# A change to a kernel

A Trainium2 kernel in raw Bass. Each change is traced through the code before it is run; then its result is given, and at the end why.

## The inputs

From the reference program:

~~~python
kernel_name = 'mk_gnn_resnorm_d1_gnn_r16_0762b3'
~~~

The reference program's inputs, by name, type and shape:

~~~text
x: float32 [512, 768]
src: int32 [16896]
dst: int32 [16896]
L0_gnn_W1: float32 [768, 6144]
L0_gnn_a_src1: float32 [8, 768]
L0_gnn_a_dst1: float32 [8, 768]
L0_gnn_b1: float32 [6144]
L0_gnn_W2: float32 [6144, 768]
L0_gnn_a_src2: float32 [1, 768]
L0_gnn_a_dst2: float32 [1, 768]
L0_gnn_b2: float32 [768]
~~~

## The kernel

This version passes the check below. Parts that the changes do not touch are left out, as marked.

~~~python
import concourse.bass as bass
from concourse import mybir
# ... lines 3 to 9 stand in the diff
    HALF = D // 2
    EJ = E // 128
    GROUPS = [27, 27, 26, 26, 26]
    STARTS = [sum(GROUPS[:g]) for g in range(len(GROUPS) + 1)]
    OHR = 11
    FIELD = 4096
# ... lines 16 to 36 stand in the diff
    def on_act(j):
# ... lines 38 to 41 left out
    with ctx:
        def sem(name):
            return ctx.enter_context(nc.semaphore(name))
        def sb(name, shape, dt, where=ctx):
            return where.enter_context(nc.sbuf_tensor(name, shape, dt))
# ... lines 47 to 58 stand in the diff
        idn = sb("idn", [128, 128], f32)
        oner = sb("oner", [128, 2], f32r)
        b1s = sb("b1s", [128, H * FT], f32)
# ... lines 62 to 68 left out
        with ExitStack() as c1:
            W1h = sb("W1h", [128, FT, D], f32r, c1)
            W1l = sb("W1l", [128, FT, D], f32r, c1)
        c2 = ctx.enter_context(ExitStack())
        xr = sb("xr", [128, NT, D], f32, c2)
        res = sb("res", [128, NT, D], f32, c2)
# ... lines 75 to 84 left out
        with ExitStack() as c3:
# ... lines 86 to 94 left out
            ioi = sb("ioi", [128, N], i32, c3)
            iof = sb("iof", [128, N], f16, c3)
# ... lines 97 to 104 stand in the diff
        y2 = sb("y2", [128, N], f32)
        gh = sb("gh", [128, FT, N], f32r)
        gl = sb("gl", [128, FT, N], f32r)
        ys = [L[:, 0, :], L[:, 1, :], y2[:, :]]
# ... lines 109 to 138 stand in the diff
            return (s_ohsa, ACT_J.index(j) + 1) if on_act(j) else (s_ohsd, DVE_J.index(j) + 1)
        def Pl_value(h, t):
            if h == 0:
                return (s_Pd, t // 2 + 1) if t % 2 else (s_Pl, t // 2 + 1)
            return s_Pl, 2 + 4 * (h - 1) + t + 1
# ... lines 144 to 152 stand in the diff
                return s_h32, 8 * h + n + 1
            if kind == "as":
                return s_amx, NT * h + NT
            if kind == "r2":
                return s_L, NT * (h + n) + NT
            if kind == "r1":
                return s_lk, NT * (h + n) + NT
            if kind == "den":
                return s_rb0, h + 1
            if kind == "A":
                return s_y, FT * h + n + 1
            return s_dn0, h + 1
# ... lines 165 to 184 stand in the diff
            def load_abc(h):
                if h > 1:
# ... lines 187 to 200 stand in the diff
                    load_raw("w2", h - 1, k)
# ... lines 202 to 220 left out
        def scalar_program(e):
# ... lines 222 to 232 left out
                e.activation(ohs[:, r, :], dist[:, z, :], ACT.Relu, bias=wf[:, j:j + 1], scale=nwf[:, j:j + 1]).then_inc(s_ohsa, 1)
# ... lines 234 to 278 stand in the diff
                            e.wait_ge(s_as02, h + 1)
                            for s, v in free:
# ... lines 281 to 290 left out
            def high_sum(h):
                s, v = sum_value(h)
                e.wait_ge(s, v)
                if h:
                    e.wait_ge(s_C, FT * (h - 1) + 1)
                e.copy(gh[:, 0, :], L[:, 0, :] if h else y2[:, :]).then_inc(s_smh, 1)
# ... lines 297 to 313 left out
            e.mul(nuf[:, :], uf[:, :], -1.0).then_inc(s_nu, 1)
            e.mul(nwf[:, :], wf[:, :], -1.0).then_inc(s_nu, 1)
            for j in range(OHR):
# ... lines 317 to 369 stand in the diff
                    high_w2(h - 1, 5)
                    scores(h, h, 0, NT, ring_bank("r2", h, 0), (gl_value(h - 1, FT - 1), (s_g, FT * h)), 3 * h + 2)
# ... lines 372 to 374 left out
                    high_sum(h)
                for c in range(FT):
# ... lines 377 to 385 stand in the diff
                high_g(h, FT - 1)
            high_w2(H - 1, 4)
# ... lines 388 to 418 left out
        def vector_program(e):
            def one_hot(j):
# ... lines 421 to 425 left out
                    e.wait_ge(s_hist, 2 * (j - OHR) + 2)
# ... lines 427 to 439 stand in the diff
                    if n and (h < H or t or not i):
                        e.wait_ge(s_asd, n if h < H else n - 1 if t else n)
                    e.tensor_tensor_reduce(
                        out=(junk2 if h == H and i else junk)[:, :], in0=get, in1=a_ap[:, i, :], op0=ALU.mult, op1=ALU.add,
                        scale=1.0, scalar=0.0, accum_out=asd[:, h % 2, i, t:t + 1]).then_inc(s_asd, 1)
# ... lines 445 to 453 stand in the diff
                n = 2 * h if h < H else 2 * H + lo
# ... lines 455 to 473 left out
            def scores(h, n, lo, hi, b1k, bc):
                d0, d1 = 128 * lo, 128 * hi
# ... lines 476 to 492 left out
            def low_P(n, t, d0, d1):
                e.wait_ge(s_Ph, NT * n + t + 1)
                e.tensor_tensor(Pl[:, t, d0:d1], L[:, t, d0:d1], Ph[:, t, d0:d1].bitcast(f32), ALU.subtract).then_inc(s_Pd, 1)
            def low_sum(h):
                e.wait_ge(s_smh, h + 1)
                e.tensor_tensor(gl[:, 0, :], L[:, 0, :] if h else y2[:, :], gh[:, 0, :].bitcast(f32), ALU.subtract).then_inc(s_sml, 1)
            def reciprocals(h, bank):
                e.wait_ge(s_den, h + 1)
                e.tensor_scalar(rb[:, :], bank[:, :], EPS, None, ALU.add).then_inc(s_rb0, 1)
                e.wait_ge(s_rb0, h + 1)
                e.reciprocal(rb[:, :], rb[:, :]).then_inc(s_rb, 1)
            def scale_A(h, c):
                m = FT * h + c
# ... lines 506 to 515 stand in the diff
                yt, et = ys[c % NY], exs[c % 2]
                e.wait_ge(s_ex, m + 1)
                e.tensor_scalar(et, et, 1.0, 1.0, ALU.min, ALU.subtract).then_inc(s_em, 1)
                e.wait_ge(s_em, m + 1)
                e.scalar_tensor_tensor(out=yt, in0=yt, scalar=b1s[:, m:m + 1], in1=et, op0=ALU.add, op1=ALU.max).then_inc(s_g, 1)
# ... lines 521 to 526 stand in the diff
            e.tensor_copy(df[:, :], di[:, :]).then_inc(s_key, 1)
            e.wait_ge(s_src, 16)
            e.tensor_scalar(up[:, :], si[:, :], 256.0, 1.0, ALU.is_ge, ALU.mult).then_inc(s_key, 1)
            e.wait_ge(s_key, 2)
            e.scalar_tensor_tensor(out=uf[:, :], in0=up[:, :], scalar=-256.0, in1=si[:, :], op0=ALU.mult, op1=ALU.add).then_inc(s_key, 1)
            e.tensor_scalar(wf[:, :], up[:, :], float(FIELD - 1), 1.0, ALU.mult, ALU.add).then_inc(s_key, 1)
# ... lines 533 to 562 stand in the diff
            low_sum(0)
            low_P(0, 1, 0, N)
# ... lines 565 to 607 stand in the diff
                e.tensor_tensor(xr[:, t, :], xr[:, t, :], b2b[:, :], ALU.add).then_inc(s_xb, 1)
# ... lines 609 to 629 left out
            for part, bank in ((0, O[3]), (1, ring_bank("r1", H, 1))):
                d0, d1 = 256 * part, 256 * part + 256
# ... lines 632 to 634 left out
            def tail_denom(part):
                lo = 2 * part
# ... lines 637 to 643 left out
            def residual(d, i):
                ob, lo, hi = D_pieces(d)[i]
# ... lines 646 to 653 left out
            def stats(d, i):
                lo, hi = D_pieces(d)[i][1:]
# ... lines 656 to 661 left out
            for d in range(NT):
# ... lines 663 to 676 left out
                if d < NT - 1:
                    e.scalar_tensor_tensor(
                        out=rs[:, d, 0:1], in0=mv[:, d, 0:1], scalar=-1.0, in1=rs[:, d, 1:2], op0=ALU.mult, op1=ALU.mult).then_inc(s_nm, 1)
                else:
# ... lines 681 to 695 stand in the diff
                e.tensor_tensor(W1l[:, k, :], Wr[:, n, :], W1h[:, k, :].bitcast(f32), ALU.subtract).then_inc(s_w1l, 1)
            def low_w2(h, k):
                n, _ = raw_slot("w2", h, k)
                m = FT * h + k
                e.wait_ge(s_w2h, m + 1)
                e.tensor_tensor(W2l[:, m % N2, :], Wr[:, n, :], W2h[:, m % N2, :].bitcast(f32), ALU.subtract).then_inc(s_w2l, 1)
# ... lines 702 to 710 stand in the diff
                        e.wait_ge(*low(a))
                        e.wait_ge(*low(b))
                    else:
                        e.wait_ge(s_sm, 3 * n + 2)
                    e.tensor_tensor(L[:, a, d0:d1], L[:, a, d0:d1], L[:, b, d0:d1], ALU.add).then_inc(s_sm, 1)
# ... lines 716 to 718 left out
            e.affine_select(
                out=idn[:, :], in_=idn[:, :], compare_op=ALU.not_equal, fill=1.0, base=0,
# ... lines 721 to 758 stand in the diff
                low_w2(H - 1, k)
            e.wait_ge(s_B, 8 * H)
            e.memset(epc[:, :], LN_EPS).then_inc(s_eps, 1)
            for t in range(NT):
                e.wait_ge(s_hh, NT * H + t + 1)
                e.tensor_tensor(hl[:, t, :], res[:, t, :], hh[:, t, :].bitcast(f32), ALU.subtract).then_inc(s_hl8, 1)
            for part in range(2):
# ... lines 766 to 777 stand in the diff
                    if between and f == 3:
                        between()
                    if t == 0 and c == 0:
                        e.wait_ge(s_w1h, FT * h + f + 1)
# ... lines 782 to 794 stand in the diff
                r = j % OHR
                if j == STARTS[g] and g > 1:
                    e.wait_ge(s_ji, 2 * (g - 2) + 2)
# ... lines 798 to 806 left out
            def sources(h, ready):
                bank = take("as", h, 0)
                e.wait_ge(s_asd, ready)
                broadcast(bank, asd[:, h % 2, 0, :], range(NT))
            def targets(h, lo, hi, banks, ready):
                e.wait_ge(s_r12, ready)
                for i, bank in zip((1, 0), banks):
# ... lines 814 to 831 stand in the diff
                        e.wait_ge(s_Ph, NT * h + t + 1)
                    e.matmul(bank[:, :], hh[:, t, cs], Ph[:, t, :], start=t == 0, stop=False)
                    if c == 0:
                        e.wait_ge(*Pl_value(h, t))
                    e.matmul(bank[:, :], hh[:, t, cs], Pl[:, t, :], start=False, stop=False)
                    if c == 0:
# ... lines 838 to 849 stand in the diff
                    elif p == 1:
                        e.wait_ge(s_w2l, m + 1)
                    else:
# ... lines 853 to 897 stand in the diff
                stage_C(H - 1, c)
# ... lines 899 to 905 left out
            def stage_D(d, t, i):
                ob, lo, hi = D_pieces(d)[i]
# ... lines 908 to 923 left out
                if t == NT - 1:
# ... lines 925 to 931 stand in the diff
# ... lines 932 to 972 left out
~~~

## The check

Each version is built for the chip and then run in the instruction-level simulator with its race detector on. The run must end, and the outputs must be finite and agree with the reference within bounds. A version can fail by a data race, a semaphore race, a deadlock, NaN or inf, wrong values, a read of memory that it has not written, or a refusal by the build. The simulator fills memory that was never written with NaN and refuses most reads of bytes that still belong to an earlier tile.

## Change 1, to the kernel above

~~~diff
--- before.py
+++ after.py
@@ -3,7 +3,7 @@
 from contextlib import ExitStack
 def gat_resnorm_kernel(nc, x, xT, src, dst, W1, as1, ad1, b1c, W2, as2, ad2, b2, out):
     f32, f32r, bf16 = mybir.dt.float32, mybir.dt.float32r, mybir.dt.bfloat16
-    i32, f16 = mybir.dt.int32, mybir.dt.float16
+    i32, u16, f16 = mybir.dt.int32, mybir.dt.uint16, mybir.dt.float16
     ALU, ACT = mybir.AluOpType, mybir.ActivationFunctionType
     N, D, H, E = 512, 768, 8, 16896
     NT, FT = N // 128, D // 128
@@ -16,21 +16,22 @@
     SLOPE, EPS, LN_EPS, BIG = 0.2, 1e-16, 1e-5, 1e30
     NR, N2, NY, LASTC = 5, 4, 3, 3
     EV, DE = 4, 12
-    B_AT = [54 + 6 * i for i in range(8)]
-    W_AT = [97 + 4 * i for i in range(6)]
-    LOADS = [key for k in range(FT) for key in (("x", 0, k), ("w1", 0, k))]
-    LOADS += [("w1", 1, k) for k in range(FT)] + [("w2", 0, k) for k in range(FT)] + [("w1", 2, k) for k in range(FT)]
-    for h in range(2, H):
+    EARLY = 3
+    X_AT = [11 + 7 * k for k in range(6)]
+    B_AT = [46 + 4 * i for i in range(8)] + [82 + 5 * i for i in range(8)]
+    LOADS = [("w1", 0, k) for k in range(FT - 1)]
+    LOADS += [("w1", h, k) for h in (1, 2) for k in range(FT)] + [("w2", 0, k) for k in range(FT)]
+    LOADS += [("w1", 3, k) for k in range(FT)] + [("w2", 1, k) for k in range(FT)]
+    for h in range(EARLY, H):
         LOADS += [("w2", h - 1, k) for k in range(FT)]
         LOADS += [("w1", h + 1, k) for k in range(FT) if h + 1 < H]
     LOADS += [("w2", H - 1, k) for k in range(FT)]
     LOAD_AT = {key: i for i, key in enumerate(LOADS)}
     def raw_slot(*key):
         return LOAD_AT[key] % NR, 16 * (LOAD_AT[key] // NR + 1)
-    RING = [("B", 0, n) for n in range(8)] + [("B", 1, 0), ("B", 1, 1), ("B", 1, 2), ("as", 0, 0), ("B", 1, 3)]
-    RING += [("r2", 0, 0), ("r1", 0, 0)] + [("A", 0, c) for c in range(FT)]
+    RING = [("B", h, n) for h in range(EARLY) for n in range(8)] + [("A", 0, 4), ("A", 0, 5)]
     for h in range(1, H):
-        RING += [("B", h, n) for n in range(8) if h > 1]
+        RING += [("B", h, n) for n in range(8) if h >= EARLY]
         RING += [("as", h, 0), ("r2", h, 0), ("r1", h, 0), ("den", h, 0)] + [("A", h, c) for c in range(FT)]
     RING += [("as", H, 0), ("r2", H, 1), ("r1", H, 1), ("tail", 0, 0), ("tail", 1, 0)]
     RING_AT = {use: i for i, use in enumerate(RING)}
@@ -47,12 +48,16 @@
         xTh = sb("xTh", [128, FT, N], f32r)
         xTl = sb("xTl", [128, FT, N], f32r)
         CT = sb("CT", [128, NT, N], f32)
+        with ExitStack() as c4:
+            Wx = sb("Wx", [128, D], f32, c4)
         Mk = sb("Mk", [128, NT, N], bf16)
         Wr = sb("Wr", [128, NR, D], f32)
         W2h = sb("W2h", [128, N2, D], f32r)
         W2l = sb("W2l", [128, N2, D], f32r)
         h32 = sb("h32", [128, 2, D], f32)
         hh = sb("hh", [128, NT, D], f32r)
+        with ExitStack() as c5:
+            xin = sb("xin", [128, FT, N], f32, c5)
         hl = sb("hl", [128, NT, D], f32r)
         abc = sb("abc", [128, 2, 2, D], f32)
         rb = sb("rb", [128, N], f32)
@@ -97,8 +102,6 @@
             ohd = sb("ohd", [128, OHR, N], bf16, c3)
             ohs = sb("ohs", [128, OHR, 256], bf16, c3)
             ji = sb("ji", [128, 2, 2, N], i32, c3)
-            jf = sb("jf", [128, 2, 2, N], i32, c3)
-            cnt = sb("cnt", [128, 2, 2, N], i32, c3)
         L = sb("L", [128, NT, N], f32)
         Ph = sb("Ph", [128, NT, N], f32r)
         Pl = sb("Pl", [128, NT, N], f32r)
@@ -109,30 +112,34 @@
         exs = [L[:, 2, :], L[:, 3, :]]
         O = [ctx.enter_context(nc.psum_tensor(f"O{i}", [128, 512], f32)) for i in range(6)]
         R = [ctx.enter_context(nc.psum_tensor(f"R{i}", [128, 512], f32)) for i in range(2)]
+        OWN = {("as", 0, 0): O[4], ("r2", 0, 0): O[0], ("r1", 0, 0): O[1], ("den", 0, 0): O[5],
+               ("A", 0, 0): O[2], ("A", 0, 1): O[3], ("A", 0, 2): O[0], ("A", 0, 3): O[1]}
         def ring_bank(*use):
-            return R[RING_AT[use] % 2]
+            return OWN[use] if use in OWN else R[RING_AT[use] % 2]
+        hs = nc.dram_tensor("h_rows", (2, NT, 128, D), f32, kind="Internal").ap()
         def Ocols(t):
             return [(O[t][:, 0:512], 0, 512), (O[4 + t // 2][:, 256 * (t % 2):256 * (t % 2) + 256], 512, 768)]
         def D_pieces(d):
             return [(O[d][:, 0:512], 0, 512), (O[4 + d % 2][:, 0:256], 512, 768)]
         PIECES = [[(0, *Ocols(0)[1]), (1, *Ocols(1)[1])], [(0, *Ocols(0)[0])], [(1, *Ocols(1)[0])],
                   [(2, *Ocols(2)[1]), (3, *Ocols(3)[1])], [(2, *Ocols(2)[0])], [(3, *Ocols(3)[0])]]
-        held = [h32[:, 0, :], h32[:, 1, :], res[:, 2, :], res[:, 3, :]]
         outv = out.rearrange("(t p) f -> p t f", p=128)
         s_src, s_dst, s_b1, s_out = sem("s_src"), sem("s_dst"), sem("s_b1"), sem("s_out")
         s_wr = [sem(f"s_wr{i}") for i in range(NR)]
+        s_xin, s_wx = [sem(f"s_xin{k}") for k in range(FT)], sem("s_wx")
+        s_sto, s_rel = [sem("s_sto0"), sem("s_sto1")], [sem("s_rel0"), sem("s_rel1")]
         s_abc = [sem(f"s_abc{i}") for i in range(4)]
         s_xr, s_b2, s_a2 = sem("s_xr"), sem("s_b2"), [sem("s_a20"), sem("s_a21")]
         s_io, s_cst, s_eps, s_iof, s_key, s_nu = (sem(n) for n in ("s_io", "s_cst", "s_eps", "s_iof", "s_key", "s_nu"))
         s_ohd, s_ohsd, s_ds, s_ohsa, s_hist = (sem(n) for n in ("s_ohd", "s_ohsd", "s_ds", "s_ohsa", "s_hist"))
-        s_ji, s_jf, s_cnt, s_CT, s_CTt, s_mk = (sem(n) for n in ("s_ji", "s_jf", "s_cnt", "s_CT", "s_CTt", "s_mk"))
+        s_ji, s_CT, s_CTt, s_mk = (sem(n) for n in ("s_ji", "s_CT", "s_CTt", "s_mk"))
         s_xh, s_xl, s_w1h, s_w1l, s_w2h, s_w2l = (sem(n) for n in ("s_xh", "s_xl", "s_w1h", "s_w1l", "s_w2h", "s_w2l"))
         s_B, s_h32, s_hh, s_hl, s_asd = (sem(n) for n in ("s_B", "s_h32", "s_hh", "s_hl", "s_asd"))
         s_as02, s_bc, s_amx, s_zm, s_mc, s_r12 = (sem(n) for n in ("s_as02", "s_bc", "s_amx", "s_zm", "s_mc", "s_r12"))
         s_L, s_lk, s_exp, s_P, s_Ph, s_Pl, s_Pd = (sem(n) for n in ("s_L", "s_lk", "s_exp", "s_P", "s_Ph", "s_Pl", "s_Pd"))
         s_sm, s_sd, s_smh, s_sml, s_den, s_rb0, s_rb = (sem(n) for n in ("s_sm", "s_sd", "s_smh", "s_sml", "s_den", "s_rb0", "s_rb"))
-        s_A, s_y, s_ex, s_em, s_g, s_gh, s_gl, s_gl0, s_C = (
-            sem(n) for n in ("s_A", "s_y", "s_ex", "s_em", "s_g", "s_gh", "s_gl", "s_gl0", "s_C"))
+        s_A, s_y, s_ex, s_em, s_g, s_gh, s_gl, s_C = (
+            sem(n) for n in ("s_A", "s_y", "s_ex", "s_em", "s_g", "s_gh", "s_gl", "s_C"))
         s_xb, s_hl8, s_prt, s_D, s_dn0, s_dn = (sem(n) for n in ("s_xb", "s_hl8", "s_prt", "s_D", "s_dn0", "s_dn"))
         s_res, s_st, s_mv, s_sq, s_rs, s_nm, s_fin = (sem(n) for n in ("s_res", "s_st", "s_mv", "s_sq", "s_rs", "s_nm", "s_fin"))
         def oh_value(j):
@@ -144,9 +151,11 @@
         def Pl_tail(part, t):
             return (s_Pd, 2 + 2 * part + t // 2 + 1) if t % 2 else (s_Pl, 30 + 2 * part + t // 2 + 1)
         def gl_value(h, c):
-            return (s_gl0, c + 1) if h == 0 else (s_gl, FT * (h - 1) + c + 1)
+            return s_gl, FT * h + c + 1
         def sum_value(h):
-            return (s_sd, 3 * h + 3) if h < 2 else (s_sm, 3 * (h - 1))
+            return (s_sm, 3 * h) if h else (s_sd, 3)
+        def w1_tile(h, k):
+            return (W2h[:, k, :], W2l[:, k, :]) if h == 1 and k < N2 else (W1h[:, k, :], W1l[:, k, :])
         def released(use):
             kind, h, n = use
             if kind == "B":
@@ -165,20 +174,15 @@
         def sync_program(e):
             e.dma_start(si[:, :], src.rearrange("(p j) -> p j", p=128)).then_inc(s_src, 16)
             e.dma_start(di[:, :], dst.rearrange("(p j) -> p j", p=128)).then_inc(s_dst, 16)
-            e.dma_start(b1s[:, :], b1c).then_inc(s_b1, 16)
             def load_raw(kind, h, k):
                 n = LOAD_AT[kind, h, k]
                 if n >= NR:
                     was, wh, wk = LOADS[n - NR]
-                    if was == "x":
-                        e.wait_ge(s_xl, wk + 1)
-                    elif was == "w1":
+                    if was == "w1":
                         e.wait_ge(s_w1l, FT * wh + wk + 1)
                     else:
                         e.wait_ge(s_w2l, FT * wh + wk + 1)
-                if kind == "x":
-                    e.dma_start(Wr[:, n % NR, 0:N], xT[128 * k:128 * k + 128, :]).then_inc(s_wr[n % NR], 16)
-                elif kind == "w1":
+                if kind == "w1":
                     e.dma_start(Wr[:, n % NR, :], W1[128 * k:128 * k + 128, D * h:D * h + D]).then_inc(s_wr[n % NR], 16)
                 else:
                     e.dma_start(Wr[:, n % NR, :], W2[D * h + 128 * k:D * h + 128 * k + 128, :]).then_inc(s_wr[n % NR], 16)
@@ -187,14 +191,56 @@
                     e.wait_ge(s_asd, 8 * (h - 2) + 8)
                 for i, a in enumerate((as1, ad1)):
                     e.dma_start(abc[:, h % 2, i, :], a[h:h + 1, :].broadcast_to([128, D])).then_inc(s_abc[2 * (h % 2) + i], 16)
+            def store_h(h, t):
+                e.wait_ge(s_h32, 8 * h + 2 * t + 2)
+                e.dma_start(hs[h - 1, t, :, :], h32[:, t % 2, :]).then_inc(s_sto[t % 2], 16)
+            def reload_h(h, t):
+                e.wait_ge(s_sto[t % 2], 64)
+                if h > 1 or t > 1:
+                    e.wait_ge(s_hl, NT * h + t - 1)
+                e.dma_start(h32[:, t % 2, :], hs[h - 1, t, :, :]).then_inc(s_rel[t % 2], 16)
+            for k in range(FT):
+                e.dma_start(xin[:, k, :], xT[128 * k:128 * k + 128, :]).then_inc(s_xin[k], 16)
+                if k < FT - 1:
+                    load_raw("w1", 0, k)
+                else:
+                    e.dma_start(Wx[:, :], W1[128 * k:128 * k + 128, 0:D]).then_inc(s_wx, 16)
             load_abc(0)
+            e.dma_start(b1s[:, :], b1c).then_inc(s_b1, 16)
             load_abc(1)
-            for key in LOADS[:22]:
-                load_raw(*key)
+            for h in (1, 2):
+                for k in range(FT):
+                    load_raw("w1", h, k)
+            store_h(1, 0)
+            for k in range(3):
+                load_raw("w2", 0, k)
+            for t in range(1, NT):
+                store_h(1, t)
             load_abc(2)
-            for key in LOADS[22:30]:
-                load_raw(*key)
-            for h in range(2, H):
+            load_raw("w2", 0, 3)
+            load_raw("w2", 0, 4)
+            store_h(2, 0)
+            load_raw("w2", 0, 5)
+            load_raw("w1", 3, 0)
+            store_h(2, 1)
+            load_raw("w1", 3, 1)
+            store_h(2, 2)
+            store_h(2, 3)
+            reload_h(1, 0)
+            reload_h(1, 1)
+            load_raw("w1", 3, 2)
+            reload_h(1, 2)
+            reload_h(1, 3)
+            for k in range(3, FT):
+                load_raw("w1", 3, k)
+            reload_h(2, 0)
+            reload_h(2, 1)
+            for k in range(FT):
+                load_raw("w2", 1, k)
+            load_abc(3)
+            reload_h(2, 2)
+            reload_h(2, 3)
+            for h in range(EARLY, H):
                 if h + 1 < H:
                     load_abc(h + 1)
                 for k in range(FT):
@@ -234,45 +280,60 @@
             def evict(g):
                 e.wait_ge(s_hist, 2 * STARTS[g + 1])
                 if g > 1:
-                    e.wait_ge(s_jf, 2 * (g - 1))
+                    e.wait_ge(s_CT, 2 * (g - 1))
                 for b in range(2):
-                    e.copy(ji[:, g % 2, b, :], O[2 * (g % 2) + b][:, :]).then_inc(s_ji, 1)
+                    e.mul(ji[:, g % 2, b, :], O[2 * (g % 2) + b][:, :], 65536.0 / FIELD).then_inc(s_ji, 1)
             def high_x(k):
-                n, v = raw_slot("x", 0, k)
-                e.wait_ge(s_wr[n], v)
-                e.copy(xTh[:, k, :], Wr[:, n, 0:N]).then_inc(s_xh, 1)
+                e.wait_ge(s_xin[k], 16)
+                e.copy(xTh[:, k, :], xin[:, k, :]).then_inc(s_xh, 1)
             def high_w1(h, k):
-                n, v = raw_slot("w1", h, k)
-                if h == 2 and k == 0:
-                    e.wait_ge(s_hl, NT + 4)
-                if h:
+                if h == 1 and k >= N2 or h == 2 and k < N2:
+                    e.wait_ge(s_B, 8)
+                elif h > 1:
                     e.wait_ge(s_B, 8 * h)
-                e.wait_ge(s_wr[n], v)
-                e.copy(W1h[:, k, :], Wr[:, n, :]).then_inc(s_w1h, 1)
+                if h == 0 and k == FT - 1:
+                    e.wait_ge(s_wx, 16)
+                    e.copy(w1_tile(h, k)[0], Wx[:, :]).then_inc(s_w1h, 1)
+                else:
+                    n, v = raw_slot("w1", h, k)
+                    e.wait_ge(s_wr[n], v)
+                    e.copy(w1_tile(h, k)[0], Wr[:, n, :]).then_inc(s_w1h, 1)
             def high_w2(h, k):
                 n, v = raw_slot("w2", h, k)
                 m = FT * h + k
                 if m >= N2:
                     e.wait_ge(s_C, m - N2 + 1)
+                else:
+                    e.wait_ge(s_B, 16)
                 e.wait_ge(s_wr[n], v)
                 e.copy(W2h[:, m % N2, :], Wr[:, n, :]).then_inc(s_w2h, 1)
             def evict_B(h, t, c):
-                m = NT * h + t
-                if m >= 2 and c == 0:
-                    e.wait_ge(s_hl, m - 1 if h != 2 or t > 1 else NT + t + 1)
+                if c == 0 and (h or t > 1):
+                    m = NT * h + t - 2
+                    if m < NT or h >= EARLY:
+                        e.wait_ge(s_hl, m + 1)
+                    else:
+                        e.wait_ge(s_sto[t % 2], 16 * ((m - NT) // 2 + 1))
+                        if m < 2 * NT:
+                            e.wait_ge(s_asd, 2 * m + 2)
                 e.wait_ge(s_B, 8 * h + 2 * t + c + 1)
                 e.copy(h32[:, t % 2, HALF * c:HALF * c + HALF], ring_bank("B", h, 2 * t + c)[:, 0:HALF]).then_inc(s_h32, 1)
-            def high_h(h, t, get, ready):
+            def high_h(h, t):
                 if h and t == 0:
                     e.wait_ge(s_A, FT * h)
-                e.wait_ge(s_h32, ready)
-                e.copy(hh[:, t, :], get).then_inc(s_hh, 1)
+                if 0 < h < EARLY:
+                    e.wait_ge(s_rel[t % 2], 32 * (h - 1) + 16 * (t // 2 + 1))
+                else:
+                    e.wait_ge(s_h32, 8 * h + 2 * t + 2)
+                e.copy(hh[:, t, :], h32[:, t % 2, :]).then_inc(s_hh, 1)
             def scaled_as(h, ready):
                 e.wait_ge(s_asd, ready)
                 e.mul(as02[:, :], asd[:, h % 2, 0, :], SLOPE).then_inc(s_as02, 1)
-            def scores(h, n, lo, hi, b2k, free, bc):
+            def scores(h, n, lo, hi, b2k, free, bc, between=None):
                 d0, d1 = 128 * lo, 128 * hi
                 for u in range(NT + 2):
+                    if between:
+                        between(u)
                     if u < NT:
                         if u == 0:
                             e.wait_ge(s_bc, bc)
@@ -317,53 +378,70 @@
                 if on_act(j):
                     one_hot(j)
             for j in range(EJ):
-                if j in B_AT:
-                    t, c = divmod(B_AT.index(j), 2)
-                    evict_B(0, t, c)
-                    if c:
-                        high_h(0, t, h32[:, t % 2, :], 2 * t + 2)
+                if j in X_AT:
+                    high_x(X_AT.index(j))
+                    high_w1(0, X_AT.index(j))
+                if j - 1 in B_AT:
+                    h, n = divmod(B_AT.index(j - 1), 8)
+                    evict_B(h, n // 2, n % 2)
+                    if h == 0 and n % 2:
+                        high_h(0, n // 2)
+                if j in B_AT[2:6]:
+                    high_w1(1, B_AT[2:6].index(j))
+                if j - 2 == B_AT[7]:
+                    high_w1(1, 4)
+                    high_w1(1, 5)
+                if j in B_AT[9:13]:
+                    high_w1(2, B_AT[9:13].index(j))
+                if j - 2 == B_AT[15]:
+                    high_w1(2, 4)
+                    high_w1(2, 5)
                 if j + OHR < EJ and on_act(j + OHR):
                     one_hot(j + OHR)
                 if j - EV in STARTS[1:5]:
                     evict(STARTS.index(j - EV) - 1)
-                if j % 4 == 1 and j // 4 < 2 * FT:
-                    if j % 8 == 1:
-                        high_x(j // 8)
+            evict(len(GROUPS) - 1)
+            high_w2(0, 0)
+            evict_B(2, 0, 0)
+            high_w2(0, 1)
+            evict_B(2, 0, 1)
+            high_w2(0, 2)
+            scaled_as(0, 8)
+            evict_B(2, 1, 0)
+            evict_B(2, 1, 1)
+            def head_2(u):
+                if u in (2, 4):
+                    evict_B(2, 2, u // 2 - 1)
+            scores(0, 0, 0, NT, ring_bank("r2", 0, 0), (), 2, head_2)
+            evict_B(2, 3, 0)
+            high_sum(0)
+            high_w2(0, 3)
+            evict_B(2, 3, 1)
+            for h in range(H):
+                if 0 < h < EARLY:
+                    scaled_as(h, 8 * h + 8)
+                    high_h(h, 0)
+                    high_h(h, 1)
+                    if h == 1:
+                        high_w2(0, 4)
+                        high_w2(0, 5)
+                        high_w1(3, 0)
+                        high_w1(3, 1)
                     else:
-                        high_w1(0, j // 8)
-                if j in W_AT:
-                    high_w1(1, W_AT.index(j))
-            evict(len(GROUPS) - 1)
-            evict_B(1, 0, 0)
-            evict_B(1, 0, 1)
-            evict_B(1, 1, 0)
-            scaled_as(0, 8)
-            evict_B(1, 1, 1)
-            scores(0, 0, 0, NT, ring_bank("r2", 0, 0), (), 2)
-            high_sum(0)
-            for t in (2, 3):
-                for c in range(2):
-                    e.wait_ge(s_B, 16)
-                    e.copy(res[:, t, HALF * c:HALF * c + HALF], O[2 * t - 4 + c][:, 0:HALF]).then_inc(s_h32, 1)
-            for h in range(H):
-                if h == 1:
-                    for c in range(FT):
-                        if c == 0:
-                            scaled_as(1, 16)
-                        if c == 2:
-                            scores(1, 1, 0, NT, ring_bank("r2", 1, 0), (gl_value(0, FT - 1), (s_g, FT)), 5)
-                            for t in range(NT):
-                                high_h(1, t, held[t], 12 if t < 2 else 16)
-                            high_sum(1)
-                        if c + 4 < FT:
-                            high_w2(0, c + 4)
-                    for k in range(4):
-                        high_w1(2, k)
-                if h > 1:
+                        for k in range(2, FT):
+                            high_w2(1, k)
+                        high_h(2, 2)
+                        high_h(2, 3)
+                    scores(h, h, 0, NT, ring_bank("r2", h, 0), (gl_value(h - 1, FT - 1), (s_g, FT * h)), 3 * h + 2)
+                    if h == 1:
+                        high_h(1, 2)
+                        high_h(1, 3)
+                    high_sum(h)
+                if h >= EARLY:
                     for t in range(NT):
                         for c in range(2):
                             evict_B(h, t, c)
-                        high_h(h, t, h32[:, t % 2, :], 8 * h + 2 * t + 2)
+                        high_h(h, t)
                         high_w2(h - 1, t)
                     scaled_as(h, 8 * h + 8)
                     high_w2(h - 1, 4)
@@ -377,9 +455,12 @@
                     exp_y(h, c)
                     if c:
                         high_g(h, c - 1)
-                    if h == 0 and c < N2:
-                        high_w2(0, c)
-                    if 0 < h < H - 1 and c < 2:
+                    if h == 1:
+                        if c < 4:
+                            high_w1(3, c + 2)
+                        else:
+                            high_w2(1, c - 4)
+                    if EARLY <= h < H - 1 and c < 2:
                         high_w1(h + 1, 4 + c)
                     if h == H - 1 and c < N2:
                         high_w2(h, c)
@@ -427,13 +508,24 @@
                 e.tensor_scalar(ohd[:, r, :], iof[:, :], df[:, j:j + 1], None, ALU.is_equal).then_inc(s_ohd, 1)
                 if not on_act(j):
                     e.tensor_scalar(ohs[:, r, :], iof[:, 0:256], uf[:, j:j + 1], wf[:, j:j + 1], ALU.is_equal, ALU.mult).then_inc(s_ohsd, 1)
-            def decode(g):
-                to = cnt if g == 0 else jf
+            def accumulate(g):
                 e.wait_ge(s_ji, 2 * g + 2)
-                if g > 1:
-                    e.wait_ge(s_cnt, g - 1)
-                e.tensor_scalar(to[:, 0, :, :], ji[:, g % 2, :, :], FIELD - 1, None, ALU.bitwise_and).then_inc(s_jf, 1)
-                e.tensor_scalar(to[:, 1, :, :], ji[:, g % 2, :, :], 12, None, ALU.logical_shift_right).then_inc(s_jf, 1)
+                for f in range(2):
+                    part, to = jp[:, g % 2, :, :, f], cv[:, f, :, :]
+                    if g == 0:
+                        e.tensor_scalar(to, part, 1.0 if f else FIELD / 65536.0, None, ALU.mult).then_inc(s_CT, 1)
+                    else:
+                        e.wait_ge(s_CT, 2 * g + f - 1)
+                        e.scalar_tensor_tensor(
+                            out=to, in0=part, scalar=1.0 if f else FIELD / 65536.0, in1=to, op0=ALU.mult, op1=ALU.add).then_inc(s_CT, 1)
+            def low_x(k):
+                e.wait_ge(s_xh, k + 1)
+                e.tensor_tensor(xTl[:, k, :], xin[:, k, :], xTh[:, k, :].bitcast(f32), ALU.subtract).then_inc(s_xl, 1)
+            def low_w1(h, k):
+                raw = Wx[:, :] if h == 0 and k == FT - 1 else Wr[:, raw_slot("w1", h, k)[0], :]
+                hi, lo = w1_tile(h, k)
+                e.wait_ge(s_w1h, FT * h + k + 1)
+                e.tensor_tensor(lo, raw, hi.bitcast(f32), ALU.subtract).then_inc(s_w1l, 1)
             def sums_h(h, t, get, a_ap):
                 for i in range(2):
                     n = 8 * h + 2 * t + i
@@ -445,9 +537,9 @@
             def wait_abc(h):
                 for i in range(2):
                     e.wait_ge(s_abc[2 * (h % 2) + i], 16 * (h // 2 + 1))
-            def low_h(h, t, get):
+            def low_h(h, t):
                 e.wait_ge(s_hh, NT * h + t + 1)
-                e.tensor_tensor(hl[:, t, :], get, hh[:, t, :].bitcast(f32), ALU.subtract).then_inc(s_hl, 1)
+                e.tensor_tensor(hl[:, t, :], h32[:, t % 2, :], hh[:, t, :].bitcast(f32), ALU.subtract).then_inc(s_hl, 1)
             def maxima(h, lo, hi, bank):
                 par = h % 2
                 ad = asd[:, par, 1, lo:hi]
@@ -506,10 +598,6 @@
                 e.wait_ge(s_A, m + 1)
                 if c == 0:
                     e.wait_ge(s_rb, h + 1)
-                if h == 0 and c >= NY:
-                    e.wait_ge(s_gl0, c - NY + 1)
-                if h == 1 and c < NY:
-                    e.wait_ge(s_gl0, FT)
                 e.tensor_tensor(ys[c % NY], ring_bank("A", h, c)[:, :], rb[:, :], ALU.mult).then_inc(s_y, 1)
             def elu(h, c):
                 m = FT * h + c
@@ -521,6 +609,8 @@
             def low_g(h, c):
                 e.wait_ge(s_gh, FT * h + c + 1)
                 e.tensor_tensor(gl[:, c, :], ys[c % NY], gh[:, c, :].bitcast(f32), ALU.subtract).then_inc(s_gl, 1)
+            cv = CT[:, :, :].rearrange("p (f b) n -> p f b n", f=2)
+            jp = ji[:, :, :, :].bitcast(u16).rearrange("p g b (n f) -> p g b n f", f=2)
             e.wait_ge(s_io, 1)
             e.tensor_copy(iof[:, :], ioi[:, :]).then_inc(s_iof, 1)
             e.wait_ge(s_dst, 16)
@@ -533,30 +623,36 @@
             for j in range(OHR):
                 one_hot(j)
             for j in range(EJ):
-                if j in B_AT[1::2]:
-                    t = B_AT.index(j) // 2
+                if j - 2 in X_AT:
+                    low_x(X_AT.index(j - 2))
+                    low_w1(0, X_AT.index(j - 2))
+                if j - 2 in B_AT[1::2]:
+                    h, t = divmod(B_AT[1::2].index(j - 2), NT)
                     if t == 0:
-                        wait_abc(0)
-                    e.wait_ge(s_h32, 2 * t + 2)
-                    sums_h(0, t, h32[:, t % 2, :], abc[:, 0, :, :])
-                    low_h(0, t, h32[:, t % 2, :])
+                        wait_abc(h)
+                    e.wait_ge(s_h32, 8 * h + 2 * t + 2)
+                    sums_h(h, t, h32[:, t % 2, :], abc[:, h, :, :])
+                    if h == 0:
+                        low_h(0, t)
+                if j - 1 in B_AT[2:6]:
+                    low_w1(1, B_AT[2:6].index(j - 1))
+                if j - 3 == B_AT[7]:
+                    low_w1(1, 4)
+                    low_w1(1, 5)
+                if j - 1 in B_AT[9:13]:
+                    low_w1(2, B_AT[9:13].index(j - 1))
+                if j - 3 == B_AT[15]:
+                    low_w1(2, 4)
+                    low_w1(2, 5)
                 if j + OHR < EJ:
                     one_hot(j + OHR)
                 if j - DE in STARTS[1:5]:
-                    decode(STARTS.index(j - DE) - 1)
-            decode(len(GROUPS) - 1)
-            cv = CT[:, :, :].rearrange("p (f b) n -> p f b n", f=2)
-            e.wait_ge(s_cnt, 3)
-            e.wait_ge(s_jf, 10)
-            for i in range(2):
-                e.tensor_tensor(cv[:, i, :, :], cnt[:, i, :, :], jf[:, i, :, :], ALU.add).then_inc(s_CT, 1)
+                    accumulate(STARTS.index(j - DE) - 1)
+            accumulate(len(GROUPS) - 1)
             for d in range(NT):
                 e.wait_ge(s_CTt, d + 1)
                 e.tensor_scalar(Mk[:, d, :], O[d][:, :], 0.0, -BIG, ALU.is_equal, ALU.mult).then_inc(s_mk, 1)
             maxima(0, 0, NT, ring_bank("as", 0, 0))
-            wait_abc(1)
-            e.wait_ge(s_h32, 10)
-            sums_h(1, 0, h32[:, 0, :], abc[:, 1, :, :])
             scores(0, 0, 0, NT, ring_bank("r1", 0, 0), 3)
             e.wait_ge(s_sd, 2)
             e.tensor_tensor(y2[:, :], y2[:, :], rb[:, :], ALU.add).then_inc(s_sd, 1)
@@ -565,43 +661,44 @@
             low_P(0, 3, 0, N)
             for h in range(H):
                 if h == 1:
-                    maxima(1, 0, NT, ring_bank("as", 1, 0))
-                    scores(1, 1, 0, NT, ring_bank("r1", 1, 0), 6)
-                    for n, (a, b) in enumerate(((0, 1), (2, 3), (0, 2))):
-                        e.wait_ge(*Pl_value(1, max(a, b)))
-                        if n == 2:
-                            e.wait_ge(s_sd, 5)
-                        e.tensor_tensor(L[:, a, :], L[:, a, :], L[:, b, :], ALU.add).then_inc(s_sd, 1)
-                    low_sum(1)
-                    for t in range(NT):
-                        low_h(1, t, held[t])
-                if h > 1:
+                    low_h(1, 0)
+                    low_h(1, 1)
+                if h == 2:
+                    low_h(2, 0)
+                    low_h(2, 1)
+                    for t in (2, 3):
+                        e.wait_ge(s_rel[t % 2], 64)
+                        sums_h(2, t, h32[:, t % 2, :], abc[:, 0, :, :])
+                        low_h(2, t)
+                if h >= EARLY:
                     for t in range(NT):
                         if t == 0:
                             wait_abc(h)
                         e.wait_ge(s_h32, 8 * h + 2 * t + 2)
                         sums_h(h, t, h32[:, t % 2, :], abc[:, h % 2, :, :])
-                        low_h(h, t, h32[:, t % 2, :])
+                        low_h(h, t)
+                if h:
                     maxima(h, 0, NT, ring_bank("as", h, 0))
                     scores(h, h, 0, NT, ring_bank("r1", h, 0), 3 * h + 3)
+                    if h == 1:
+                        low_h(1, 2)
+                        low_h(1, 3)
                     low_sum(h)
-                reciprocals(h, ring_bank("den", h, 0) if h else O[4])
+                    if h == 1:
+                        wait_abc(2)
+                        for t in range(2):
+                            e.wait_ge(s_rel[t], 48)
+                            sums_h(2, t, h32[:, t, :], abc[:, 0, :, :])
+                reciprocals(h, ring_bank("den", h, 0))
                 for c in range(FT):
                     scale_A(h, c)
-                    if h and c > 1:
+                    if c > 1:
                         low_g(h, c - 2)
                     if c:
                         elu(h, c - 1)
-                    if h == 0 and c == 1:
-                        e.wait_ge(s_h32, 12)
-                        sums_h(1, 1, h32[:, 1, :], abc[:, 1, :, :])
-                    if h == 0 and c in (2, 3):
-                        e.wait_ge(s_h32, 16)
-                        sums_h(1, c, res[:, c, :], abc[:, 1, :, :])
                 elu(h, FT - 1)
-                if h:
-                    low_g(h, FT - 2)
-                    low_g(h, FT - 1)
+                low_g(h, FT - 2)
+                low_g(h, FT - 1)
             e.wait_ge(s_xr, 16)
             e.wait_ge(s_b2, 16)
             for t in range(NT):
@@ -681,15 +778,6 @@
                     e.tensor_scalar(
                         res[:, d, :], res[:, d, :], mv[:, d, 0:1], rs[:, d, 1:2], ALU.subtract, ALU.mult).then_inc(s_fin, 1)
         def gpsimd_program(e):
-            def add_counts(g):
-                e.wait_ge(s_jf, 2 * g + 2)
-                if g > 1:
-                    e.wait_ge(s_cnt, g - 1)
-                e.tensor_tensor(cnt[:, :, :, :], cnt[:, :, :, :], jf[:, :, :, :], ALU.add).then_inc(s_cnt, 1)
-            def low_x(k):
-                n, _ = raw_slot("x", 0, k)
-                e.wait_ge(s_xh, k + 1)
-                e.tensor_tensor(xTl[:, k, :], Wr[:, n, 0:N], xTh[:, k, :].bitcast(f32), ALU.subtract).then_inc(s_xl, 1)
             def low_w1(h, k):
                 n, _ = raw_slot("w1", h, k)
                 e.wait_ge(s_w1h, FT * h + k + 1)
@@ -702,9 +790,6 @@
             def low_P(n, t, d0, d1):
                 e.wait_ge(s_Ph, NT * n + t + 1)
                 e.tensor_tensor(Pl[:, t, d0:d1], L[:, t, d0:d1], Ph[:, t, d0:d1].bitcast(f32), ALU.subtract).then_inc(s_Pl, 1)
-            def low_g0(c):
-                e.wait_ge(s_gh, c + 1)
-                e.tensor_tensor(gl[:, c, :], ys[c % NY], gh[:, c, :].bitcast(f32), ALU.subtract).then_inc(s_gl0, 1)
             def sums_P(n, d0, d1, low):
                 for i, (a, b) in enumerate(((0, 1), (2, 3), (0, 2))):
                     if i < 2:
@@ -721,38 +806,29 @@
                 pattern=[[-1, 128]], channel_multiplier=1).then_inc(s_cst, 1)
             e.wait_ge(s_cst, 2)
             e.tensor_scalar(oner[:, :], idn[:, 0:2], 0.0, 1.0, ALU.mult, ALU.add).then_inc(s_cst, 1)
-            for j in range(EJ):
-                if j - DE in STARTS[2:5]:
-                    add_counts(STARTS.index(j - DE) - 1)
-                if j % 4 == 1 and j // 4 < 2 * FT:
-                    if j % 8 == 1:
-                        low_x(j // 8)
-                    else:
-                        low_w1(0, j // 8)
-                if j in W_AT:
-                    low_w1(1, W_AT.index(j))
+            for k in range(3):
+                low_w2(0, k)
             low_P(0, 0, 0, N)
             low_P(0, 2, 0, N)
-            for c in range(FT):
-                if c > 1:
-                    low_g0(c - 2)
-                if c < N2:
-                    low_w2(0, c)
-            low_g0(FT - 2)
-            low_g0(FT - 1)
-            low_w2(0, 4)
-            low_w2(0, 5)
-            for t in range(NT):
-                low_P(1, t, 0, N)
-            for k in range(FT):
-                low_w1(2, k)
-            for h in range(2, H):
-                for k in range(FT):
-                    low_w2(h - 1, k)
+            low_w2(0, 3)
+            for h in range(1, H):
+                if h == 1:
+                    low_w2(0, 4)
+                    low_w2(0, 5)
+                    low_w1(3, 0)
+                    low_w1(3, 1)
+                elif h == 2:
+                    for k in range(2, FT):
+                        low_w1(3, k)
+                    for k in range(FT):
+                        low_w2(1, k)
+                else:
+                    for k in range(FT):
+                        low_w2(h - 1, k)
                 for t in range(NT):
                     low_P(h, t, 0, N)
-                sums_P(h - 2, 0, N, lambda t, h=h: Pl_value(h, t))
-                if h + 1 < H:
+                sums_P(h - 1, 0, N, lambda t, h=h: Pl_value(h, t))
+                if EARLY <= h < H - 1:
                     for k in range(FT):
                         low_w1(h + 1, k)
             for k in range(FT):
@@ -766,12 +842,13 @@
                 d0, d1 = 256 * part, 256 * part + 256
                 low_P(H + part, 0, d0, d1)
                 low_P(H + part, 2, d0, d1)
-                sums_P(6 + part, d0, d1, lambda t, part=part: Pl_tail(part, t))
+                sums_P(7 + part, d0, d1, lambda t, part=part: Pl_tail(part, t))
         def tensor_program(e):
             def take(*use):
-                n = RING_AT[use]
-                if n > 1:
-                    e.wait_ge(*released(RING[n - 2]))
+                if use not in OWN:
+                    n = RING_AT[use]
+                    if n > 1:
+                        e.wait_ge(*released(RING[n - 2]))
                 return ring_bank(*use)
             def half_B(h, t, c, bank, between=None):
                 for f in range(FT):
@@ -782,13 +859,14 @@
                         if h == 0:
                             e.wait_ge(s_xh, f + 1)
                     xs, ws = slice(128 * t, 128 * t + 128), slice(HALF * c, HALF * c + HALF)
-                    e.matmul(bank[:, 0:HALF], xTh[:, f, xs], W1h[:, f, ws], start=f == 0, stop=False)
+                    hi, lo = w1_tile(h, f)
+                    e.matmul(bank[:, 0:HALF], xTh[:, f, xs], hi[:, ws], start=f == 0, stop=False)
                     if t == 0 and c == 0:
                         e.wait_ge(s_w1l, FT * h + f + 1)
-                    e.matmul(bank[:, 0:HALF], xTh[:, f, xs], W1l[:, f, ws], start=False, stop=False)
+                    e.matmul(bank[:, 0:HALF], xTh[:, f, xs], lo[:, ws], start=False, stop=False)
                     if h == 0 and t == 0 and c == 0:
                         e.wait_ge(s_xl, f + 1)
-                    m = e.matmul(bank[:, 0:HALF], xTl[:, f, xs], W1h[:, f, ws], start=False, stop=f == FT - 1)
+                    m = e.matmul(bank[:, 0:HALF], xTl[:, f, xs], hi[:, ws], start=False, stop=f == FT - 1)
                 m.then_inc(s_B, 1)
             def count_block(j):
                 g = max(i for i in range(len(GROUPS)) if STARTS[i] <= j)
@@ -814,18 +892,15 @@
                     if bank is None:
                         bank = take(("r1", "r2")[i], h, 1 if h == H else 0)
                     broadcast(bank, r12[:, i, :], range(lo, hi))
-            def denominators(h, bank):
-                if h:
-                    bank = take("den", h, 0)
+            def denominators(h):
+                bank = take("den", h, 0)
                 e.wait_ge(s_smh, h + 1)
                 e.matmul(bank[:, :], oner[:, 0:1].broadcast_to([128, 128]), gh[:, 0, :], start=True, stop=False)
                 e.wait_ge(s_sml, h + 1)
                 e.matmul(bank[:, :], oner[:, 0:1].broadcast_to([128, 128]), gl[:, 0, :], start=False, stop=True).then_inc(s_den, 1)
-            def stage_A(h, c, between=None):
+            def stage_A(h, c):
                 bank = take("A", h, c)
                 for t in range(NT):
-                    if t == 0 and between:
-                        between()
                     cs = slice(128 * c, 128 * c + 128)
                     if c == 0:
                         e.wait_ge(s_hh, NT * h + t + 1)
@@ -838,12 +913,10 @@
                         e.wait_ge(s_hl, NT * h + t + 1)
                     m = e.matmul(bank[:, :], hl[:, t, cs], Ph[:, t, :], start=False, stop=t == NT - 1)
                 m.then_inc(s_A, 1)
-            def stage_C(h, c, groups=range(6), between=None):
+            def stage_C(h, c, groups=range(6)):
                 m = FT * h + c
                 q = m % N2
                 for p, (ga, wa) in enumerate(((gh, W2h), (gh, W2l), (gl, W2h))):
-                    if between and p == 1:
-                        between()
                     if p == 0:
                         e.wait_ge(s_w2h, m + 1)
                         e.wait_ge(s_gh, m + 1)
@@ -853,45 +926,47 @@
                         e.wait_ge(*gl_value(h, c))
                     first, last = h == 0 and c == 0 and p == 0, h == H - 1 and c == FT - 1 and p == 2
                     for n in groups:
+                        if first:
+                            e.wait_ge(*((s_amx, NT), (s_y, 3), (s_y, 4), (s_rb0, 1), (s_y, 1), (s_y, 2))[n])
                         for t, ob, lo, hi in PIECES[n]:
                             mm = e.matmul(ob, ga[:, c, 128 * t:128 * t + 128], wa[:, q, lo:hi],
                                           start=first and (hi - lo == 512 or t % 2 == 0), stop=last, skip_group_check=True)
                 mm.then_inc(s_C, 1)
             for j in range(EJ):
                 if j in B_AT:
-                    t, c = divmod(B_AT.index(j), 2)
-                    half_B(0, t, c, take("B", 0, 2 * t + c))
+                    h, n = divmod(B_AT.index(j), 8)
+                    half_B(h, n // 2, n % 2, take("B", h, n))
                 count_block(j)
-            for n in range(4):
-                if n == 3:
-                    e.wait_ge(s_CT, 2)
+            for n in range(8):
+                if n == 2:
+                    e.wait_ge(s_CT, 2 * len(GROUPS))
                     e.wait_ge(s_cst, 2)
-                    e.wait_ge(s_ji, 10)
+                    e.wait_ge(s_ji, 2 * len(GROUPS))
                     for d in range(NT):
                         for s in range(NT):
                             m = e.transpose(O[d][:, 128 * s:128 * s + 128], CT[:, s, 128 * d:128 * d + 128], idn[:, :])
                         m.then_inc(s_CTt, 1)
                     sources(0, 8)
-                half_B(1, n // 2, n % 2, take("B", 1, n))
-            for n in range(4):
-                e.wait_ge(s_mk, n + 1)
-                half_B(1, 2 + n // 2, n % 2, O[n], (lambda: targets(0, 0, NT, (None, None), 2)) if n == 0 else None)
-            stage_A(0, 0, lambda: denominators(0, O[4]))
-            for c in range(1, FT):
+                half_B(2, n // 2, n % 2, take("B", 2, n),
+                       (lambda: targets(0, 0, NT, (ring_bank("r2", 0, 0), ring_bank("r1", 0, 0)), 2)) if n == 4 else None)
+            for c in range(FT):
+                if c == 2:
+                    denominators(0)
+                    e.wait_ge(s_L, NT)
+                if c == 3:
+                    e.wait_ge(s_lk, NT)
                 stage_A(0, c)
-            e.wait_ge(s_h32, 16)
-            e.wait_ge(s_rb0, 1)
             for h in range(1, H):
-                if h > 1:
+                if h >= EARLY:
                     for n in range(8):
                         half_B(h, n // 2, n % 2, take("B", h, n))
                 for c in range(FT):
-                    stage_C(h - 1, c, between=(lambda: targets(1, 0, NT, (None, None), 4)) if h == 1 and c == 2 else None)
+                    stage_C(h - 1, c)
                     if c == 0:
                         sources(h, 8 * h + 8)
-                    if c == 1 and h > 1:
+                    if c == 1:
                         targets(h, 0, NT, (None, None), 2 * h + 2)
-                denominators(h, None)
+                denominators(h)
                 for c in range(FT):
                     stage_A(h, c)
             for c in range(LASTC):
@@ -925,7 +1000,7 @@
                     m.then_inc(s_D, 1)
             def tail_denominators(part):
                 bank = take("tail", part, 0)
-                e.wait_ge(s_sm, 3 * (6 + part) + 3)
+                e.wait_ge(s_sm, 3 * (7 + part) + 3)
                 for d in range(2 * part, 2 * part + 2):
                     m = e.matmul(bank[:, 2 * d:2 * d + 2], L[:, 0, 128 * d:128 * d + 128], oner[:, 0:2].bitcast(f32),
                                  start=d == 2 * part, stop=True, skip_group_check=True)
~~~

### Trace

1. The hunks, in order.
   - Constants: `u16`, `EARLY = 3`, `X_AT`, a new `B_AT` of 16 entries, and new `LOADS` and `RING`.
   - SBUF: `Wx` (3072 B) in c4, closed before `Mk`; `xin` (12288 B) in c5, closed before `hl`; `jf` and `cnt` removed.
   - PSUM: `OWN` pins eight head-0 uses (as, r2, r1, den and A(0,0) to A(0,3)) to O[0..5]. DRAM `hs` is added.
   - Semaphores: `s_xin`, `s_wx`, `s_sto` and `s_rel` added; `s_jf`, `s_cnt` and `s_gl0` dropped; `gl_value` and `sum_value` renumbered; `w1_tile` puts head 1, k<4 in W2h/W2l.
   - Sync queue: new load order, `store_h`, `reload_h`.
   - ScalarE: `evict` scales by 16; `high_x`, `high_w1`, `evict_B` and `high_h` get new waits; new order in the `j` loop.
   - VectorE: `accumulate` replaces `decode`; `low_x` and `low_w1` arrive from GpSimd; new order in the `j` loop.
   - GpSimd: its `j` loop goes; `sums_P` is renumbered.
   - TensorE: B halves of heads 0 and 1 in the `j` loop, head 2 after it; per-bank waits in the first `stage_C`.

2. Space. `Wx` at 3072 B is covered by `Mk` at 4096 B, and `xin` at 12288 B by `hl` at 4·768·4 = 12288 B. c3 shrinks by two 8192 B tiles. The peak does not grow.

3. Aliases. Does `hl` overwrite `xin` early? `low_x(5)` runs on VectorE at j = 48, and `low_h(0, 0)` at j = 52 behind its wait on s_hh, which follows through `high_h(0, 0)`, s_h32 and s_B from `half_B(0,0)`, and that waited s_xl 6. ScalarE's reads of `xin` are covered by `e.wait_ge(s_xh, k + 1)` in `low_x`. `Mk` is written after VectorE's last read of `Wx`, and ScalarE's read is covered by s_w1h. Closed.

4. Decoding counts. ScalarE writes (a + 4096b)·16 = 16a + 65536b as int32. Low half times 1/16 gives a, and the high half gives b. `accumulate(g)` adds two to s_CT, so five groups give 10, matching `e.wait_ge(s_CT, 2 * len(GROUPS))`. For g = 2 the ScalarE wait is s_CT >= 2, so ji slot 0 has been read. Closed.

5. DRAM round trip. Store (1,0) gives s_sto[0] = 16, (1,2) 32, (2,0) 48 and (2,2) 64; every reload waits for 64. `evict_B(1, 2, 0)` has m = 4, waiting s_sto[0] >= 16 and s_asd >= 10. `evict_B(2, 0, 0)` has m = 6, waiting 32 and 14. `evict_B(3, 0, 0)` has m = 10, waiting s_hl >= 11. `reload_h(2, 2)` waits s_hl >= 9, after `low_h(2, 0)`, which itself follows `sums_h(2, 0)`. s_rel runs 16, 32, 48, 64, matching `32 * (h - 1) + 16 * (t // 2 + 1)`. Only one DMA per semaphore is in flight. The Trainium skill's DMA page warns that two in flight sharing one semaphore break such counts; here they do not. Closed.

6. OWN banks. A(0,2) on O[0] follows s_L >= 4 and A(0,3) on O[1] follows s_lk >= 4. The first `stage_C` waits s_amx 4 (O[4]), s_y 3 (O[0]), s_y 4 (O[1]), s_rb0 1 (O[5]), s_y 1 (O[2]) and s_y 2 (O[3]). Each matches the reader of that bank. Closed.

7. Weight tiles. Head 1, k<4 first-uses W2h; `high_w2(0, k<4)` waits s_B >= 16. Head 2, k<4 waits 8; k>=4 waits 16; head 3 waits 24. s_w1l goes from VectorE (18 increments) to GpSimd only after s_B >= 24, which needs the first 18. Closed.

8. Schedule of the `j` loops.
   - `X_AT = [11 + 7 * k for k in range(6)]` is 11, 18, 25, 32, 39, 46.
   - `B_AT` begins 46, 50, 54, 58, 62, 66, 70, 74, then 82, 87, ..., 117.
   - First trips: ScalarE does `high_x(0)` and `high_w1(0, 0)` at j = 11; VectorE does their lows at j = 13. TensorE has no half_B yet, so nothing blocks.
   - Middle: k = 3 is at 32 on ScalarE and 34 on VectorE, also free.
   - Last: k = 5 is at j = 46 on ScalarE, and `if j - 2 in X_AT` puts `low_x(5)` and `low_w1(0, 5)` at j = 48 on VectorE.

9. Does TensorE need those lows too early? At j = 46 TensorE runs `half_B(h, n // 2, n % 2, take("B", h, n))` with h = n = 0, and only then `count_block(j)`. In that half f = 5 waits `e.wait_ge(s_w1l, FT * h + f + 1)`, which is 6, and `e.wait_ge(s_xl, f + 1)`, also 6. Both sixth increments come from VectorE at its j = 48. TensorE therefore holds `count_block(46)` until VectorE passes j = 46 and 47.

10. Can VectorE pass j = 46? There `j - 2` is 44, in neither list; `j - 1` and `j - 3` match nothing. It calls `one_hot(57)`. The printed wait is `e.wait_ge(s_hist, 2 * (j - OHR) + 2)`, with argument 57: 2·46 + 2 = 94. `evict` counts two s_hist per block (`2 * STARTS[g + 1]`), so 94 means blocks 0 to 46 done. Block 46 is behind the blocked half on TensorE.

11. Could the omitted guard on that wait skip 57? Slot 57 % 11 = 2 is slot 46 % 11 = 2, still holding the one-hot that `count_block(46)` has to read. Skipping the wait would overwrite it, so the reuse of the ring itself demands the wait. `one_hot(58)` at j = 47 likewise needs block 47.

12. Could another engine supply s_xl or s_w1l? GpSimd's `low_x` is removed and its `low_w1` calls begin with head 3. TensorE's matmuls run in program order per the Trainium skill's TensorE page, and a queued wait cannot be overtaken by `count_block(46)`. The cycle is: half_B(0,0) → low_x(5) → one_hot(57) → count_block(46) → half_B(0,0).

13. The version before escaped this: its first half was at TensorE j = 54, its last W1 split at j = 45, and the lows ran on GpSimd, which waited on no s_hist ring.

14. Remaining places. Head 1's last tiles are split at VectorE j = 77 and used at TensorE j = 82, free. Head 2's last are split at j = 120, used after the loop. `store_h(1, 0)` sits behind the load of w1(2,5), which needs `low_w1(2, 0)` at VectorE j = 88; `evict_B(1, 2, 0)` needs it at ScalarE j = 103, free.

15. Weighing. Only the cycle of steps 9 to 12 stays open, and it holds on every schedule, since each edge is program order or a semaphore wait. The forecast is a hang in the histogram phase at block 46, before any output is written.

Verdict before the run: it deadlocks (chance of passing: 4 in 100).

### Result

The version deadlocked.

~~~text
DeadlockException: Deadlock detected!
simulate(): machine quiescent with 35 timeline(s) still parked — deadlock:
  core 0 I-1857: parked on SemWait { wait: SyncWait { sync_type: semaphore, id: 138, ant_name: Some("s_hist"), wait_mode: sem_ge_imm, wait_value: Some(94), wait_reg: None }, receive_overhead_ns: 7 }
  core 0 I-3228: parked on SemWait { wait: SyncWait { sync_type: semaphore, id: 147, ant_name: Some("s_w2h"), wait_mode: sem_ge_imm, wait_value: Some(1), wait_reg: None }, receive_overhead_ns: 35 }
[cut]
~~~

## Trying a fix

Steps 9 to 12 found it: s_hist 94 is `one_hot(57)` awaiting block 46; s_w2h 1 is GpSimd downstream; the rest is cut. Lows must precede VectorE's j = 46. A second cycle, missed: `scaled_as(2, 24)` precedes `high_h(2, 0)`, and `high_w2(1, 5)` precedes `high_h(2, 2)`.

~~~diff
--- before.py
+++ after.py
@@ -18,5 +18,5 @@
     EV, DE = 4, 12
     EARLY = 3
-    X_AT = [11 + 7 * k for k in range(6)]
+    X_AT = [8 + 7 * k for k in range(6)]
     B_AT = [46 + 4 * i for i in range(8)] + [82 + 5 * i for i in range(8)]
     LOADS = [("w1", 0, k) for k in range(FT - 1)]
@@ -420,7 +420,10 @@
             for h in range(H):
                 if 0 < h < EARLY:
-                    scaled_as(h, 8 * h + 8)
                     high_h(h, 0)
                     high_h(h, 1)
+                    if h == 2:
+                        for t in (2, 3):
+                            high_h(h, t)
+                    scaled_as(h, 8 * h + 8)
                     if h == 1:
                         high_w2(0, 4)
@@ -431,6 +434,4 @@
                         for k in range(2, FT):
                             high_w2(1, k)
-                        high_h(2, 2)
-                        high_h(2, 3)
                     scores(h, h, 0, NT, ring_bank("r2", h, 0), (gl_value(h - 1, FT - 1), (s_g, FT * h)), 3 * h + 2)
                     if h == 1:
~~~

The last lows now run at VectorE j = 45, after ScalarE's j = 43. For head 2, all four `high_h` calls precede the s_asd >= 24 wait, so the low, reload and sum chain can finish. `high_w2(1, 5)` needs `stage_C(1, 1)`, behind `sources(2, 24)`, and now follows those calls. Counts and space stay the same. Left-out lines and values of the new path remain the main risk. Chance of passing: 80 in 100.

The patched version passed the check.

The pass bears out that the patch breaks the closed waits. The two head-2 cycles had no run of their own, and the patched version was not run on a chip. "Lows must precede VectorE's j = 46" is too strict: in that trip the lows stand before `one_hot(57)`, so j = 46 itself serves. The patch gives up doing `high_w2(1, 2)` to `high_w2(1, 4)` ahead of the last `high_h` calls.

## Why change 1 failed

The rule comes from the code: a semaphore wait holds an in-order engine queue, so what it waits for may not depend, through any chain of queues and waits, on a later instruction of the same queue. The skill pages state in-order matmuls and VectorE's FIFO, so a chip would hang too (not run). Before the change, GpSimd made these lows without an `s_hist` wait.

For head 2 the rule is the same, by reading alone: its reloads refill the buffers `h32` only after `low_h`, which needs `high_h`. A wait on ScalarE for sums over the later tiles therefore has to follow the `high_h` calls of the earlier ones. Before the change no row was reloaded: head 1's sums read `h32` and `res` without needing a `high_h` of head 1, and from head 2 on `high_h` stood ahead of `scaled_as`.

The trace in hindsight. The forecast was right. Steps 9 to 12 decided it, and the value 94 in step 10 is the message's own. Step 15 is false: "Only the cycle of steps 9 to 12 stays open". At head 2, `scaled_as(h, 8 * h + 8)` needs s_asd 24, hence `sums_h(2, 3)`, s_rel[1] 64, `reload_h(2, 3)`, s_hl 10, `low_h(2, 1)` and `high_h(2, 1)`, which stands behind that `scaled_as` on ScalarE. Step 5 matched the counts but did not follow this chain, so its "Closed." is false too. A further cycle ran through `high_w2(1, 5)` (s_C 8) ahead of `high_h(2, 2)`, with `sources(2, 24)` holding TensorE. Neither was run alone, and the patched version reorders both away.

To carry over. When split work moves onto the engine that refills a ring, compare the loop index at which it is produced with the index at which the ring's consumer engine first waits for it. For reloaded buffers, follow each wait through every engine's program order, not only its count.
